# A change to a kernel

A Trainium2 kernel in raw Bass. Each change is traced through the code before it is run; then its result is given, and at the end why.

## The inputs

From the reference program:

~~~python
kernel_name = 'mk_flamingo_gated_d1_seqx_r8_7c6253'
~~~

The reference program's inputs, by name, type and shape:

~~~text
x: float32 [64, 64, 256]
ctx_2048: float32 [64, 64, 256]
pos_BxS2: int32 [64, 64]
itok_BxS_4096_4607: int32 [64, 64]
g_xattn: float32 [1]
g_ffn: float32 [1]
L0_xattn_Wq: float32 [2048, 256]
L0_xattn_Wk: float32 [512, 256]
L0_xattn_Wv: float32 [512, 256]
L0_xattn_Wo: float32 [256, 2048]
L0_xattn_q_norm_w: float32 [128]
L0_xattn_k_norm_w: float32 [128]
L0_ffn_w_router: float32 [256, 8]
L0_ffn_w_gate: float32 [8, 256, 176]
L0_ffn_w_up: float32 [8, 256, 176]
L0_ffn_w_down: float32 [8, 176, 256]
L0_ffn_ws_gate: float32 [256, 352]
L0_ffn_ws_up: float32 [256, 352]
L0_ffn_ws_down: float32 [352, 256]
~~~

## The kernel

This version passes the check below. Parts that the changes do not touch are left out, as marked.

~~~python
import concourse.bass as bass
from concourse import mybir
from contextlib import ExitStack
import numpy as np
F32 = mybir.dt.float32
F32R = mybir.dt.float32r
I32 = mybir.dt.int32
U32 = mybir.dt.uint32
BF16 = mybir.dt.bfloat16
ALU = mybir.AluOpType
ACT = mybir.ActivationFunctionType
AX = mybir.AxisListType
P = 128
B, S, D = 64, 64, 256
H, KVH, HD = 16, 4, 128
REP = H // KVH
NB = P // S
TILES = B * S // P
PAIRS = TILES // 2
DC = D // P
HALF = HD // 2
E, TOPK, F, FS = 8, 2, 176, 352
FC = -(-FS // P)
FW = FC * P
EFC = -(-F // P)
EFW = EFC * P
REST, AGAIN = F - P, P // 2
STRIDE = B * S + P
PAD_TILES = 2
PAD = (PAD_TILES + 1) * P
QUAD = 4
SLOTS = -(-(TOPK * TILES + E - 1) // QUAD) * QUAD
TURNS = SLOTS // 2
EARLY = 12
RING = 8
ROUTED_RING = 4
ROUTED_SCALE = 2.5
SCALE = float(np.float32(1.0) / np.sqrt(np.float32(HD)))
RMS_EPS, LN_EPS = 1e-6, 1e-5
TWO_PI = (6.28125, 0.0019350051879882812, 2 * np.pi - 6.28125 - 0.0019350051879882812)
ROUND = 1.5 * 2.0 ** 23
PI_BELOW = 3.1415925
PASSES = ((0, 0), (0, 1), (1, 0))
HI, LO = 0, 1
def need(eng, sem, count):
    if not isinstance(count, int) or count > 0:
        eng.wait_ge(sem, count)
def walk(eng, body, pairs=PAIRS, start=1):
    for i in range(start):
        body(i, i == 0, False)
    with eng.Fori(start, pairs - 1) as i:
        body(i, False, False)
    body(pairs - 1, False, True)
def flamingo(nc, x, ctxT, posx, posc, invf, g_xattn, g_ffn, q_w, k_w, wq, wkv, wo, wr, wg, wd, out):
    ctx = ExitStack()
    with ctx:
        cursor = [-(-nc.sbuf_base // 64) * 64]
        def sb(name, shape, dt, at=None):
            size = int(np.prod(shape[1:])) * mybir.dt.size(dt)
            where = cursor if at is None else at
            t = nc.alloc_sbuf_tensor_at(name, shape, dt, offset=where[0])
            where[0] += -(-size // 64) * 64
            return t
        def parts(name, shape, at=None):
            return [sb(f"{name}_{p}", shape, F32R, at) for p in ("hi", "lo")]
# ... lines 66 to 69 left out
        eps_rms = sb("eps_rms", [P, 8], F32)
        eps_ln = sb("eps_ln", [P, 1], F32)
        half_pi = sb("half_pi", [P, 1], F32)
        expert_no = sb("expert_no", [P, E], F32)
        ln_stats = sb("ln_stats", [P, 6], F32)
        ln_mv = sb("ln_mv", [P, 2, 2], F32)
        ln_ve = sb("ln_ve", [P, 2], F32)
        ln_rstd = sb("ln_rstd", [P, 2], F32)
        ln2_stats = sb("ln2_stats", [P, 6], F32)
        ln2_mv = sb("ln2_mv", [P, 2], F32)
        ln2_ve = sb("ln2_ve", [P, 1], F32)
        ln2_rstd = sb("ln2_rstd", [P, 1], F32)
        wr_raw = sb("wr_raw", [P, DC, E], F32)
        wr_both = sb("wr", [P, DC, 2, E], F32R)
        wr_s = [wr_both[:, :, a, :] for a in (HI, LO)]
        stage_at = list(cursor)
        GU, DN = 2 * FS + 2 * E * F, FC + E * EFC
        wg_at = list(cursor)
        wg_raw = sb("wg_raw", [P, DC, GU], F32)
        wd_at = list(cursor)
        wd_raw = sb("wd_raw", [P, DN, D], F32)
        wg_lo = sb("wg_lo", [P, DC, GU], F32R, wg_at)
        wd_lo = sb("wd_lo", [P, DN, D], F32R, wd_at)
        wq_raw = sb("wq_raw", [P, DC, H * HD], F32, stage_at)
        wkv_raw = sb("wkv_raw", [P, DC, KVH, 2 * HD], F32, stage_at)
        wo_raw = sb("wo_raw", [P, H, D], F32, stage_at)
        assert stage_at[0] <= cursor[0] and EFC == 2 and REST <= AGAIN
        stage_end = cursor[0]
        phase_at = list(cursor)
        wq_s = parts("wq", [P, DC, H * HD])
        wkv_s = parts("wkv", [P, DC, KVH, 2 * HD])
        phase_end = cursor[0]
        wo_at = list(cursor)
        wo_s = parts("wo", [P, H, D])
        wo_end = cursor[0]
        turn_at = list(cursor)
        w_cos = sb("w_cos", [P, 3, 2, HALF], F32)
        w_sin = sb("w_sin", [P, 3, 2, HALF], F32)
        trig_raw = [sb(f"trig_raw{p}", [P, 3, 2, HALF], F32) for p in range(2)]
        cos_w = [sb(f"cos_w{p}", [P, 3, 2, HALF], F32) for p in range(2)]
        sin_w = [sb(f"sin_w{p}", [P, 3, 2, HALF], F32) for p in range(2)]
        turn_end = cursor[0]
        routed_at = list(cursor)
        x_in = [sb(f"x_in{p}", [P, D], F32) for p in range(2)]
        x_res = [sb(f"x_res{p}", [P, D], F32) for p in range(2)]
        x1_out = [sb(f"x1_out{p}", [P, D], F32) for p in range(2)]
        ctx_raw = [sb(f"ctx_raw{p}", [P, DC, P], F32) for p in range(2)]
        x_n = sb("x_n", [P, D], F32)
        routed_end = cursor[0]
        ring_at = list(cursor)
        kv_in = [parts(f"kv_in{p}", [P, DC, 4, S]) for p in range(2)]
        ring_end = cursor[0]
        free_at = list(cursor)
        junk = sb("junk", [P, REP + NB, HD], BF16)
        qk_ms = [sb(f"qk_ms{p}", [P, REP + NB], F32) for p in range(2)]
        qk_me = sb("qk_me", [P, REP + NB], F32)
        qk_r = [sb(f"qk_r{p}", [P, REP + NB], F32) for p in range(2)]
        q_rot = [sb(f"q_rot{p}", [P, REP, HD], F32) for p in range(2)]
        q_sin = [sb(f"q_sin{p}", [P, REP, HD], F32) for p in range(2)]
        k_rot = [sb(f"k_rot{p}", [P, NB, HD], F32) for p in range(2)]
        k_sin = [sb(f"k_sin{p}", [P, NB, HD], F32) for p in range(2)]
        v_s = [sb(f"v{g}", [P, NB, HD], F32) for g in range(KVH)]
        early_at = list(cursor)
        qT = sb("qT", [P, NB, REP, S], F32)
        kT = sb("kT", [P, NB, P], F32)
        probs = sb("probs", [P, REP, P], F32)
        pT = sb("pT", [P, NB, REP * S], F32)
        aT = parts("aT", [P, REP, NB, S])
        early_end = cursor[0]
        row_max = sb("row_max", [P, REP], F32)
        neg_max = [sb(f"neg_max{p}", [P, REP], F32) for p in range(2)]
        row_sum = [sb(f"row_sum{p}", [P, REP], F32) for p in range(2)]
        row_inv = [sb(f"row_inv{p}", [P, REP], F32) for p in range(2)]
        late_at = list(cursor)
        free_end = cursor[0]
        CH = 8
        NCH = 2 * TILES // CH
        X0 = NCH // 2
        turn_p = sb("turn_p", [P, CH, HALF], F32, stage_at)
        pos_f = sb("pos_f", [P, 2 * TILES], F32, stage_at)
        sincos = [sb(f"sincos{c}", [P, CH, 2, HALF], F32,
                     early_at if c in (0, X0) else stage_at if c == 2 else None) for c in range(NCH)]
        invf_s = sb("invf_s", [P, HALF], F32, early_at)
        pos_i = sb("pos_i", [P, 2 * TILES], I32, early_at)
        assert early_at[0] <= early_end and cursor[0] <= nc.sbuf_usable_end, (early_at, early_end, cursor)
        wg_s = [sb("wg_hi", [P, DC, GU], F32R, phase_at), wg_lo]
        wd_s = [sb("wd_hi", [P, DN, D], F32R, phase_at), wd_lo]
        assert phase_at[0] <= phase_end and stage_at[0] <= stage_end, (phase_at, phase_end, stage_at, stage_end)
        y_n = [sb(f"y_n{p}", [P, D], F32, late_at) for p in range(2)]
        yT_both = [sb(f"yT{p}", [P, 2, DC, P], F32R, late_at) for p in range(2)]
        yT = [[yT_both[p][:, a, :, :] for a in (HI, LO)] for p in range(2)]
        below = sb("below", [P, P], F32R, late_at)
        ones = sb("ones", [P, P], F32R, late_at)
        below_f = sb("below_f", [P, P], F32, late_at)
        zeros = sb("zeros", [P, D], F32, late_at)
        logits = sb("logits", [P, E], F32, late_at)
        top_v = sb("top_v", [P, 8], F32, late_at)
        top_i = sb("top_i", [P, 8], U32, late_at)
        top_f = sb("top_f", [P, TOPK], F32, late_at)
        lead = sb("lead", [P, 1], F32, late_at)
        lead_t = sb("lead_t", [P, 1], F32, late_at)
        share = sb("share", [P, TOPK], F32, late_at)
        pick = sb("pick", [P, TOPK, E], F32, late_at)
        mask = sb("mask", [P, E], F32R, late_at)
        seen = sb("seen", [P, E], F32R, late_at)
        ranked = sb("ranked", [P, TOPK, E], F32, late_at)
        rank = sb("rank", [P, TOPK], F32, late_at)
        row_f = sb("row_f", [P, TOPK], F32, late_at)
        row_i = [sb(f"row_i{p}", [P, TOPK], I32, late_at) for p in range(2)]
        w_all = sb("w_all", [P, TILES, TOPK], F32, late_at)
        e_all = sb("e_all", [P, TILES, TOPK], F32, late_at)
        rank_all = sb("rank_all", [P, TILES, TOPK], F32, late_at)
        count = sb("count", [P, E], F32, late_at)
        first_pad = sb("first_pad", [P, E], I32, late_at)
        full = sb("full", [P, E], F32, late_at)
        upto = [sb(f"upto{n}", [P, E], F32, late_at) for n in range(4)]
        slot_no = sb("slot_no", [P, SLOTS], F32, late_at)
        s_expert, s_first, s_valid, s_row, s_a, s_b = [sb(n, [P, SLOTS], F32, late_at) for n in (
            "s_expert", "s_first", "s_valid", "s_row", "s_a", "s_b")]
        slot_expert = sb("slot_expert", [P, SLOTS], I32, late_at)
        slot_row = sb("slot_row", [P, SLOTS], I32, late_at)
        yS_both = [sb(f"yS{r}", [P, 2, DC, P], F32R, late_at if r < RING // 2 else ring_at) for r in range(RING)]
        yS = [[yS_both[r][:, a, :, :] for a in (HI, LO)] for r in range(RING)]
        assert late_at[0] <= nc.sbuf_usable_end and ring_at[0] <= ring_end, (late_at, ring_at, ring_end)
        past = sb("past", [P, SLOTS, E], F32, free_at)
        past_w = sb("past_w", [P, SLOTS, E], F32, free_at)
        at_e = sb("at_e", [P, TILES * TOPK, E], F32, free_at)
        at_w = sb("at_w", [P, TILES * TOPK, E], F32, free_at)
        at_s = sb("at_s", [P, TILES * TOPK], F32, free_at)
        at_f = sb("at_f", [P, TILES * TOPK], F32, free_at)
        at_all = sb("at_all", [P, TILES, TOPK], I32, free_at)
        s_in = [sb(f"s_in{p}", [P, D], F32, free_at) for p in range(2)]
        sT = [parts(f"sT{p}", [P, DC, P], free_at) for p in range(2)]
        s_silu = [sb(f"s_silu{p}", [P, F], F32, free_at) for p in range(2)]
        s_hid = [sb(f"s_hid{p}", [P, EFW], F32, free_at) for p in range(2)]
        s_hT = [parts(f"s_hT{p}", [P, EFC, P], free_at) for p in range(2)]
        s_out = [sb(f"s_out{p}", [P, D], F32, free_at) for p in range(2)]
        x1_all = sb("x1_all", [P, TILES, D], F32, wo_at)
        silu = [sb(f"silu{p}", [P, FS], F32, turn_at) for p in range(2)]
        hid = [sb(f"hid{p}", [P, FW], F32, turn_at) for p in range(2)]
        hT = parts("hT", [P, FC, P], turn_at)
        o_out = [sb(f"o_out{p}", [P, D], F32, turn_at) for p in range(2)]
        routed = [[sb(f"routed{r}{j}", [P, D], F32, routed_at) for j in range(TOPK)] for r in range(ROUTED_RING)]
        assert wo_at[0] <= wo_end and turn_at[0] <= turn_end and routed_at[0] <= routed_end, (
            wo_at, wo_end, turn_at, turn_end, routed_at, routed_end)
        assert free_at[0] <= free_end, (free_at, free_end)
        trig = nc.dram_tensor("trig_scratch", (2, TILES, P, 2, HALF), F32, kind="Internal").ap()
        x1_dram = nc.dram_tensor("x1_scratch", (TILES, P, D), F32, kind="Internal").ap()
        yT_dram = nc.dram_tensor("yT_scratch", (TILES, P, 2 * D), F32, kind="Internal").ap()
        xs_dram = nc.dram_tensor("xs_scratch", (E * STRIDE, D), F32, kind="Internal").ap()
        ys_dram = nc.dram_tensor("ys_scratch", (SLOTS * P, D), F32, kind="Internal").ap()
        def bank(name):
            return ctx.enter_context(nc.psum_tensor(name, [P, 512], F32))
        b_q, b_kv, b_qT, b_kT, b_sc, b_pT, b_aT, b_o = [
            bank(n) for n in ("b_q", "b_kv", "b_qT", "b_kT", "b_sc", "b_pT", "b_aT", "b_o")]
        b_count = b_pT
        b_sg, b_shT, b_sT, b_sy = [b_q, b_kv], [b_qT, b_kT], [b_sc, b_pT], [b_aT, b_o]
        b_early, b_late = (b_q, b_kv, b_qT, b_sc), (b_q, b_sc, b_pT, b_aT)
        def sem(name):
            return ctx.enter_context(nc.semaphore(name))
        ld_pos, ld_const, ld_wq, ld_wkv, ld_w2 = map(sem, ("ld_pos", "ld_const", "ld_wq", "ld_wkv", "ld_w2"))
        ld_wo = [sem(f"ld_wo{n}") for n in range(2)]
        ld_x, ld_ctx, ld_trig, ld_res, ld_slot = [[sem(f"{n}{p}") for p in range(2)] for n in (
            "ld_x", "ld_ctx", "ld_trig", "ld_res", "ld_slot")]
        ld_yS = [sem(f"ld_yS{r}") for r in range(RING // 2)]
        ld_routed = [sem(f"ld_routed{r}") for r in range(ROUTED_RING)]
        ld_x1 = [sem(f"ld_x1_{q}") for q in range(2)]
        ld_wr, st_yT, st_xs, st_pad = map(sem, ("ld_wr", "st_yT", "st_xs", "st_pad"))
        st_trig_first, st_trig = map(sem, ("st_trig_first", "st_trig"))
        st_x1, st_ys, st_out = [[sem(f"{n}{p}") for p in range(2)] for n in ("st_x1", "st_ys", "st_out")]
        consts_set, pos_ready, wsin_ready, sin_ready, gates_ready = map(sem, (
            "consts_set", "pos_ready", "wsin_ready", "sin_ready", "gates_ready"))
        step_v, angle_v, step_p, angle_p = map(sem, ("step_v", "angle_v", "step_p", "angle_p"))
        abs_ready = sem("abs_ready")
        w_hi, w_lo, wo_lo = map(sem, ("w_hi", "w_lo", "wo_lo"))
        q_done, kv_done, qT_done, kT_done, sc_done, pT_done, aT_done, o_done, xT_done = map(sem, (
            "q_done", "kv_done", "qT_done", "kT_done", "sc_done", "pT_done", "aT_done", "o_done", "xT_done"))
        q_sq, k_sq, q_out, exp_done, pT_out, aT_hi, x_hi, ctx_hi = map(sem, (
            "q_sq", "k_sq", "q_out", "exp_done", "pT_out", "aT_hi", "x_hi", "ctx_hi"))
        (v_out, k_out, k_turned, q_turned, max_found, max_ready, inv_ready, aT_lo, stats_done, ln_var,
         x_normed, x_lo, ctx_lo, x1_ready) = map(sem, (
             "v_out", "k_out", "k_turned", "q_turned", "max_found", "max_ready", "inv_ready", "aT_lo",
             "stats_done", "ln_var", "x_normed", "x_lo", "ctx_lo", "x1_ready"))
        p_normed, p_normed2, me_done, r_ready, q_summed, q_ready, k_ready, ve_done, rstd_ready, \
            cos_ready, sin_w_ready = map(sem, (
                "p_normed", "p_normed2", "me_done", "r_ready", "q_summed", "q_ready", "k_ready",
                "ve_done", "rstd_ready", "cos_ready", "sin_w_ready"))
        (wr_hi, wr_lo, below_set, below_cut, below_ready, stats2, var2, ve2_done, rstd2_ready, y_normed, yT_done, yT_hi,
         yT_lo, lg_done, lg_copied, top_found, lead_ready, idx_found, lead_done, top_copied, share_ready, pick_ready,
         w_ready, mask_ready, rk_done, rk_read, seen_ready, rank_ready, row_f_ready, row_ready) = map(sem, (
             "wr_hi", "wr_lo", "below_set", "below_cut", "below_ready", "stats2", "var2", "ve2_done", "rstd2_ready",
             "y_normed", "yT_done", "yT_hi", "yT_lo", "lg_done", "lg_copied", "top_found", "lead_ready", "idx_found",
             "lead_done", "top_copied", "share_ready", "pick_ready", "w_ready", "mask_ready", "rk_done", "rk_read",
             "seen_ready", "rank_ready", "row_f_ready", "row_ready"))
        (w2_hi, wg_lo_done, wd_lo_done, counts_done, early_read, table_step, tables_ready) = map(
            sem, ("w2_hi", "wg_lo_done", "wd_lo_done", "counts_done", "early_read", "table_step", "tables_ready"))
        sT_done, sT_hi, sT_lo, sg_done, s_silu_done, s_hid_ready, shT_done, shT_hi, shT_lo, sy_done, s_out_ready = map(
            sem, ("sT_done", "sT_hi", "sT_lo", "sg_done", "s_silu_done", "s_hid_ready", "shT_done", "shT_hi", "shT_lo",
                  "sy_done", "s_out_ready"))
        (gate_done, up_done, silu_done, pad_done, hid_ready, hT_done, hT_hi, hT_lo, y_done, shared_ready, mix_step,
         out_ready) = map(sem, (
             "gate_done", "up_done", "silu_done", "pad_done", "hid_ready", "hT_done", "hT_hi", "hT_lo", "y_done",
             "shared_ready", "mix_step", "out_ready"))
        SPLITS, WO_SPLITS = 4 + 2, 4
        N_CONST = 11
        block = ctx.enter_context(nc.Block())
        def split_pieces():
            for c in range(4):
                yield tuple(w[:, :, 512 * c:512 * c + 512] for w in (wq_raw, *wq_s)) + (ld_wq,)
                if c == 0:
                    for d in range(DC):
                        yield tuple(w[:, d, :, :] for w in (wkv_raw, *wkv_s)) + (ld_wkv,)
            for c in range(4):
                yield tuple(w[:, 4 * c:4 * c + 4, :] for w in (wo_raw, *wo_s)) + (ld_wo[c // 2],)
        QUERY_SPLITS = (1, 4, 5, 6)
        KV_SPLITS = 3
        WG_PIECES = [(c, o) for o in range(2 * FS, GU, 2 * FS) for c in range(DC)] + [(c, 0) for c in range(DC)]
        WD_PIECES = [(o, o + 2 * EFC) for o in range(FC, DN, 2 * EFC)] + [(0, FC)]
        SHARED_G, SHARED_D = (8, 9), 4
        W2_ORDER = [("g", n) for n in SHARED_G] + [("d", SHARED_D)] + [("g", n) for n in range(4)]
        for n in range(4):
            W2_ORDER += [("d", n)] + [("g", m) for m in range(4 + 2 * n, min(6 + 2 * n, 8))]
        first_late = [t for t in range(EARLY, TILES)]
        MIX_ORDER = [t for pair in zip(range(EARLY), first_late) for t in pair] + first_late[EARLY:]
        def banks(t):
            gate, up, hT_bank, y = b_early if t < EARLY else b_late
            return gate, up, hT_bank, b_o if 6 <= t < EARLY else y
        def mixes(t):
            def by(j):
                return min(TILES, max(0, (7 * j - 15) // 5))
            j = t - EARLY
            return range(by(j), TILES if t == TILES else by(j + 1))
        def w2_piece(kind, n):
            if kind == "g":
                c, o = WG_PIECES[n]
                return tuple(w[:, c, o:o + 2 * FS] for w in (wg_raw, *wg_s))
            a, b = WD_PIECES[n]
            return tuple(w[:, a:b, :] for w in (wd_raw, *wd_s))
        def angle_steps(nce, chunks, spare, link, settle, done):
            shape = [P, CH, HALF]
            def each(step):
                for c in chunks:
                    link(step(c, sincos[c][:, :, 1, :], sincos[c][:, :, 0, :]), len(chunks))
            each(lambda c, a, turn: nce.tensor_tensor(
                a, pos_f[:, c * CH:(c + 1) * CH].unsqueeze(2).to_broadcast(shape),
                invf_s[:].unsqueeze(1).to_broadcast(shape), ALU.mult))
            each(lambda c, a, turn: nce.tensor_scalar(turn, a, 1 / (2 * np.pi), ROUND, ALU.mult, ALU.add))
            each(lambda c, a, turn: nce.tensor_scalar(turn, turn, 1.0, -ROUND, ALU.mult, ALU.add))
            for part in TWO_PI:
                if spare is None:
                    each(lambda c, a, turn: nce.scalar_tensor_tensor(out=a, in0=turn, scalar=-part, in1=a, op0=ALU.mult,
                                                                     op1=ALU.add))
                else:
                    each(lambda c, a, turn: nce.tensor_scalar(spare, turn, -part, 0.0, ALU.mult, ALU.add))
                    each(lambda c, a, turn: nce.tensor_tensor(a, a, spare, ALU.add))
            for n, c in enumerate(chunks):
                if n == 1:
                    settle()
                a = sincos[c][:, :, 1, :]
                nce.tensor_scalar(a, a, PI_BELOW, -PI_BELOW, ALU.min, ALU.max).then_inc(done, 1)
        CHUNKS_V = (0, X0, 1, X0 + 1, 3, X0 + 3)
        CHUNKS_P = (2, X0 + 2)
        @block.sync
        def _(sp):
            sp.dma_start(pos_i[:, 0:TILES], posc).then_inc(ld_pos, 16)
            sp.dma_start(pos_i[:, TILES:2 * TILES], posx).then_inc(ld_pos, 16)
            sp.dma_start(invf_s[:], invf).then_inc(ld_pos, 16)
            def load_inputs(t, p):
                need(sp, x_normed, t - 1)
                sp.dma_start(x_in[p][:], x[bass.ds(t, 1), :, :].rearrange("a p n -> p (a n)")).then_inc(ld_x[p], 16)
                need(sp, ctx_lo, t - 1)
                sp.dma_start(ctx_raw[p][:], ctxT[bass.ds(t, 1), :, :, :].rearrange("a p c n -> p (a c) n")) \
                  .then_inc(ld_ctx[p], 16)
            def load_trig(t, p):
                need(sp, sin_w_ready, t - 1)
                t_x = trig[1, bass.ds(t, 1), :, :, :].rearrange("a p c n -> p (a c n)")
                t_c = trig[0, bass.ds(t, 1), :, :, :].rearrange("a p c n -> p (a c n)")
                sp.dma_start(trig_raw[p][:, 0, :, :].rearrange("p c n -> p (c n)"), t_x).then_inc(ld_trig[p], 16)
                for b in range(NB):
                    first, second = (t_c, t_x) if b == 0 else (t_x, t_c)
                    sp.dma_start(trig_raw[p][0:S, 1 + b, :, :].rearrange("p c n -> p (c n)"),
                                 first[b * S:(b + 1) * S, :]).then_inc(ld_trig[p], 16)
                    sp.dma_start(trig_raw[p][S:P, 1 + b, :, :].rearrange("p c n -> p (c n)"),
                                 second[b * S:(b + 1) * S, :]).then_inc(ld_trig[p], 16)
            load_inputs(0, 0)
            sp.dma_start(wq_raw[:], wq).then_inc(ld_wq, 16)
            sp.dma_start(wkv_raw[:], wkv).then_inc(ld_wkv, 16)
            for n, w in ((0, q_w), (1, k_w), (2, k_w)):
                row = w.rearrange("(a n) -> a n", a=1)
                sp.dma_start(w_cos[:, n, :, :].rearrange("p a b -> p (a b)"),
                             row.to_broadcast([P, HD])).then_inc(ld_const, 16)
# ... lines 361 to 365 left out
            sp.dma_start(wr_raw[:], wr).then_inc(ld_wr, 16)
            sp.dma_start(wo_raw[:, 0:H // 2, :], wo[:, 0:H // 2, :]).then_inc(ld_wo[0], 16)
            def load_residual(t, p):
                need(sp, x1_ready, t - 1)
                sp.dma_start(x_res[p][:], x[bass.ds(t, 1), :, :].rearrange("a p n -> p (a n)")).then_inc(ld_res[p], 16)
            def store_x1(t, p):
                need(sp, x1_ready, t + 1)
                sp.dma_start(x1_dram[bass.ds(t, 1), :, :].rearrange("a p n -> p (a n)"), x1_out[p][:]) \
                  .then_inc(st_x1[p], 16)
            def store_yT(t, p):
                need(sp, yT_lo, t + 1)
                sp.dma_start(yT_dram[bass.ds(t, 1), :, :].rearrange("a p n -> p (a n)"),
                             yT_both[p][:].rearrange("p a c n -> p (a c n)").bitcast(F32)).then_inc(st_yT, 16)
# ... lines 379 to 390 left out
            def load_x1(q):
                some = (slice(0, X1_SPLIT), slice(X1_SPLIT, TILES))[q]
                sp.dma_start(x1_all[:, some, :], x1_dram[some, :, :].rearrange("t p n -> p t n")).then_inc(ld_x1[q], 16)
            sp.wait_ge(st_trig_first, 16 * 2)
            load_trig(0, 0)
            load_inputs(1, 1)
            sp.dma_start(wo_raw[:, H // 2:H, :], wo[:, H // 2:H, :]).then_inc(ld_wo[1], 16)
            def pair(i, first, last):
                for p in range(2):
# ... lines 400 to 406 left out
                        for r in range(RING // 2):
                            load_yS(r)
                    if isinstance(i, int) and i == 1:
                        w, raw = ((wg, wg_raw), (wd, wd_raw))[p]
                        sp.dma_start(raw[:], w).then_inc(ld_w2, 16)
                    if not (first and p == 0):
                        store_x1(t - 1, 1 - p)
                        store_yT(t - 1, 1 - p)
                if first:
                    sp.wait_ge(w_lo, SPLITS)
                    sp.wait_ge(wo_lo, WO_SPLITS)
                    sp.wait_ge(st_trig, 16 * (NCH - 2))
            walk(sp, pair, start=2)
            for t in range(RING // 2, RING):
                load_yS(t)
            sp.wait_ge(tables_ready, 1)
            sp.wait_ge(st_xs, 16 * TOPK * (TILES - PAD_TILES))
            for e in range(E):
                n_e = sp.value_load(first_pad[0:1, e:e + 1], min_val=0, max_val=(TILES - PAD_TILES) * P)
                sp.dma_start(xs_dram[bass.ds(n_e + e * STRIDE, PAD), :].rearrange("(a p) n -> p a n", p=P),
                             zeros[:].unsqueeze(1).to_broadcast([P, PAD // P, D])).then_inc(st_pad, 16)
            sp.wait_ge(o_done, 4 * TILES)
            for p in range(2):
                sp.wait_ge(st_x1[p], 16 * (PAIRS - 1))
            load_x1(0)
            store_x1(TILES - 1, 1)
            store_yT(TILES - 1, 1)
            for p in range(2):
                sp.wait_ge(st_x1[p], 16 * PAIRS)
            load_x1(1)
            for t in range(RING, 2 * RING):
                load_yS(t)
            sp.wait_ge(tables_ready, 2)
            sp.wait_ge(st_xs, 16 * TOPK * TILES)
            def load_slot(m, p):
                row = sp.value_load(slot_row[0:1, bass.ds(m, 1)], min_val=0, max_val=E * STRIDE - P)
                need(sp, sT_done, m - 1)
                sp.dma_start(s_in[p][:], xs_dram[bass.ds(row, P), :]).then_inc(ld_slot[p], 16)
            load_slot(0, 0)
            load_slot(1, 1)
            for t in range(2 * RING, EARLY + RING):
                load_yS(t)
            def slots(i, first, last):
                for p in range(2):
                    m = 2 * i + p
                    if not last:
                        load_slot(m + 2, p)
            walk(sp, slots, TURNS, start=2)
            def store_out(m):
                sp.wait_ge(out_ready, m + 1)
                sp.dma_start(out[MIX_ORDER[m], :, :], o_out[m % 2][:]).then_inc(st_out[m % 2], 16)
            for t in range(EARLY + RING, TILES):
                load_yS(t)
                for m in mixes(t - RING):
                    store_out(m)
            for t in range(TILES - RING, TILES + 1):
                for m in mixes(t):
                    store_out(m)
            for p in range(2):
                sp.wait_ge(st_out[p], 16 * PAIRS)
        @block.gpsimd
        def _(pool):
            nc.gpsimd.memset(ident[:], 0.0).then_inc(consts_set, 1)
            nc.gpsimd.memset(minus_half[:], -0.5).then_inc(consts_set, 1)
            nc.gpsimd.memset(eps_rms[:], RMS_EPS).then_inc(consts_set, 1)
            nc.gpsimd.memset(eps_ln[:], LN_EPS).then_inc(consts_set, 1)
            nc.gpsimd.memset(half_pi[:], np.pi / 2).then_inc(consts_set, 1)
            nc.gpsimd.iota(expert_no[:], pattern=[[1, E]], base=0, channel_multiplier=0,
                           allow_small_or_imprecise_dtypes=True).then_inc(consts_set, 1)
            pool.wait_ge(consts_set, 6)
            nc.gpsimd.affine_select(out=ident[:], in_=ident[:], compare_op=ALU.not_equal, fill=1.0, base=0,
                                    pattern=[[-1, P]], channel_multiplier=1).then_inc(consts_set, 1)
            steps = [0]
            def link(ins, chunks):
                steps[0] += 1
                ins.then_inc(step_p, 1)
                pool.wait_ge(step_p, steps[0])
            def angles(c):
                angle_steps(nc.gpsimd, (c,), turn_p[:], link, None, angle_p)
            def cos_table(i, p):
                pool.wait_ge(ld_trig[p], 80 * (i + 1))
                nc.gpsimd.tensor_tensor(cos_w[p][:], trig_raw[p][:, :, 0:1, :].to_broadcast([P, 3, 2, HALF]), w_cos[:],
                                        ALU.mult).then_inc(cos_ready, 1)
            def sin_table(p):
                nc.gpsimd.tensor_tensor(sin_w[p][:], trig_raw[p][:, :, 1:2, :].to_broadcast([P, 3, 2, HALF]), w_sin[:],
                                        ALU.mult).then_inc(sin_w_ready, 1)
            def layer_rstd(t, p):
                need(pool, ln_var, t + 1)
                nc.gpsimd.tensor_tensor(ln_ve[:, p:p + 1], ln_mv[:, p, 1:2], eps_ln[:], ALU.add).then_inc(ve_done, 1)
                need(pool, ve_done, t + 1)
                nc.gpsimd.tensor_tensor(ln_rstd[:, p:p + 1], ln_ve[:, p:p + 1], minus_half[:, 0:1], ALU.pow) \
                  .then_inc(rstd_ready, 1)
            def scales(n, g):
                need(pool, q_sq, n + 1)
                need(pool, k_sq, n + 1)
                nc.gpsimd.tensor_tensor(qk_me[:], qk_ms[g % 2][:], eps_rms[:, 0:REP + NB], ALU.add).then_inc(me_done, 1)
                need(pool, me_done, n + 1)
                nc.gpsimd.tensor_tensor(qk_r[g % 2][:], qk_me[:], minus_half[:, 0:REP + NB], ALU.pow).then_inc(r_ready, 1)
            def query_sum(n, g):
                need(pool, q_turned, n + 1)
                nc.gpsimd.tensor_tensor(q_rot[g % 2][:], q_rot[g % 2][:], q_sin[g % 2][:], ALU.add) \
                  .then_inc(q_summed, 1)
                need(pool, q_summed, n + 1)
                nc.gpsimd.tensor_tensor(q_rot[g % 2][:], q_rot[g % 2][:],
                                        qk_r[g % 2][:, 0:REP].unsqueeze(2).to_broadcast([P, REP, HD]), ALU.mult) \
                  .then_inc(q_ready, 1)
            def key_sum(n, g):
                need(pool, k_turned, n + 1)
                nc.gpsimd.tensor_tensor(k_rot[g % 2][:], k_rot[g % 2][:], k_sin[g % 2][:], ALU.add) \
                  .then_inc(k_ready, 1)
            def layer_rstd2(t):
                need(pool, var2, t + 1)
                nc.gpsimd.tensor_tensor(ln2_ve[:], ln2_mv[:, 1:2], eps_ln[:], ALU.add).then_inc(ve2_done, 1)
                need(pool, ve2_done, t + 1)
                nc.gpsimd.tensor_tensor(ln2_rstd[:], ln2_ve[:], minus_half[:, 0:1], ALU.pow).then_inc(rstd2_ready, 1)
            def scatter(t, p, j):
                nc.gpsimd.indirect_dma_start(out=xs_dram[:, :],
                                             out_offset=bass.IndirectOffsetOnAxis(ap=row_i[p][:, j:j + 1], axis=0),
                                             in_=y_n[p][:], in_offset=None).then_inc(st_xs, 16)
            layer_rstd(0, 0)
            pool.wait_ge(pos_ready, 1)
            for c in CHUNKS_P[:2]:
                angles(c)
            pool.wait_ge(wsin_ready, 1)
            cos_table(0, 0)
            sin_table(0)
            def wo_lo_part(n):
                raw, hi, lo, loaded = list(split_pieces())[n]
                pool.wait_ge(w_hi, n + 1)
                nc.gpsimd.tensor_tensor(lo, raw, hi.bitcast(F32), ALU.subtract).then_inc(wo_lo, 1)
            wo_lo_part(SPLITS)
            scales(0, 0)
            query_sum(0, 0)
            wo_lo_part(SPLITS + 1)
            key_sum(0, 0)
            def pair(i, first, last):
                for u in range(2 * KVH):
                    p, g = divmod(u, KVH)
                    t, n = 2 * i + p, 8 * i + u
                    end = last and p == 1
                    if not (end and g == 3):
                        scales(n + 1, g + 1)
                        query_sum(n + 1, g + 1)
                        if g == 1 and not first:
                            need(pool, row_ready, t - 1)
                        if g == 2 and not first:
                            need(pool, st_xs, 32 * (t - 2) + 16)
                        if g == 3 and not first:
                            need(pool, st_xs, 32 * (t - 1))
                        key_sum(n + 1, g + 1)
                    if g in (1, 2) and not first:
                        scatter(t - 2, p, g - 1)
                    if g == 0 and not end:
                        cos_table(i + p, 1 - p)
                        layer_rstd(t + 1, 1 - p)
                    if g == 2 and not end:
                        sin_table(1 - p)
                    if g == 1 and not (first and p == 0):
                        layer_rstd2(t - 1)
                    if first and u == KVH:
                        pool.wait_ge(below_set, 1)
                        nc.gpsimd.affine_select(out=below_f[:], in_=below_f[:], compare_op=ALU.is_gt, fill=0.0, base=0,
                                                pattern=[[1, P]], channel_multiplier=-1).then_inc(below_cut, 1)
                        nc.gpsimd.iota(slot_no[:], pattern=[[1, SLOTS]], base=0, channel_multiplier=0,
                                       allow_small_or_imprecise_dtypes=True).then_inc(below_cut, 1)
            walk(pool, pair)
            def down_lo(n):
                pool.wait_ge(w2_hi, W2_ORDER.index(("d", n)) + 1)
                raw, hi, lo = w2_piece("d", n)
                nc.gpsimd.tensor_tensor(lo, raw, hi.bitcast(F32), ALU.subtract).then_inc(wd_lo_done, 1)
            down_lo(SHARED_D)
            pool.wait_ge(st_xs, 16 * TOPK * (TILES - 2))
            pool.wait_ge(st_pad, 16 * E)
            pool.wait_ge(row_ready, TILES - 1)
            scatter(TILES - 2, 0, 0)
            layer_rstd2(TILES - 1)
            pool.wait_ge(st_xs, 16 * (TOPK * (TILES - 2) + 1))
            scatter(TILES - 2, 0, 1)
            for n in range(2):
                down_lo(n)
            pool.wait_ge(st_xs, 16 * TOPK * (TILES - 1))
            pool.wait_ge(row_ready, TILES)
            scatter(TILES - 1, 1, 0)
            down_lo(2)
            pool.wait_ge(st_xs, 16 * (TOPK * (TILES - 1) + 1))
            scatter(TILES - 1, 1, 1)
            down_lo(3)
            pool.wait_ge(tables_ready, 3)
            for p in range(2):
                pool.wait_ge(st_ys[p], 16 * TURNS)
            def gather(m):
                r, t = m % ROUTED_RING, MIX_ORDER[m]
                if m >= ROUTED_RING:
                    pool.wait_ge(out_ready, m - ROUTED_RING + 1)
                for j in range(TOPK):
                    nc.gpsimd.indirect_dma_start(out=routed[r][j][:], out_offset=None, in_=ys_dram[:, :],
                                                 in_offset=bass.IndirectOffsetOnAxis(ap=at_all[:, t, j:j + 1], axis=0)) \
                      .then_inc(ld_routed[r], 16)
            for m in range(TILES):
                gather(m)
        @block.scalar
        def _(act):
            act.wait_ge(consts_set, 6)
            nc.scalar.activation(gates[:, 0:1], half_pi[:], ACT.Sin)
            turns = [0]
            def tables(c):
                if c in CHUNKS_V:
                    act.wait_ge(angle_v, CHUNKS_V.index(c) + 1)
                else:
                    act.wait_ge(angle_p, CHUNKS_P.index(c) + 1)
                turns[0] += 1
                cos, sin = sincos[c][:, :, 0, :], sincos[c][:, :, 1, :]
                nc.scalar.activation(cos, sin, ACT.Abs).then_inc(abs_ready, 1)
                nc.scalar.activation(sin, sin, ACT.Sin)
                act.wait_ge(abs_ready, turns[0])
                nc.scalar.activation(cos, cos, ACT.Sin, bias=half_pi[:], scale=-1.0).then_inc(sin_ready, 1)
                act.wait_ge(sin_ready, turns[0])
                src, t0 = divmod(c * CH, TILES)
                act.dma_start(trig[src, t0:t0 + CH, :, :, :].rearrange("t p c n -> p t (c n)"),
                              sincos[c][:].rearrange("p t c n -> p t (c n)")) \
                   .then_inc(st_trig_first if c in (0, X0) else st_trig, 16)
            pieces = list(split_pieces())
            def split_hi(some):
                for raw, hi, lo, loaded in some:
                    act.wait_ge(loaded, 16)
                    nc.scalar.activation(hi, raw, ACT.Copy).then_inc(w_hi, 1)
            def key_squares(n, g):
                need(act, kv_done, n + 1)
                kv = b_kv[:].rearrange("p (b w n) -> p b w n", b=NB, w=2)
                nc.scalar.activation(v_s[g % KVH][:], kv[:, :, 1, :], ACT.Copy).then_inc(v_out, 1)
                for b in range(NB):
                    last = nc.scalar.activation(junk[:, REP + b, :], kv[:, b, 0, :], ACT.Square, scale=HD ** -0.5,
                                                accum_out=qk_ms[g % 2][:, REP + b:REP + b + 1])
                last.then_inc(k_sq, 1)
            def query_squares(n, g):
                need(act, q_done, n + 1)
                for h in range(REP):
                    last = nc.scalar.activation(junk[:, h, :], b_q[:, h * HD:(h + 1) * HD], ACT.Square, scale=HD ** -0.5,
                                                accum_out=qk_ms[g % 2][:, h:h + 1])
                last.then_inc(q_sq, 1)
            def queries_out(n, g):
                need(act, qT_done, n + 1)
                nc.scalar.activation(qT[:].rearrange("p b h s -> p h b s"),
                                     b_qT[:].rearrange("p (h b s) -> p h b s", h=REP, b=NB), ACT.Copy).then_inc(q_out, 1)
            def probs_out(n, g):
                need(act, pT_done, n + 1)
                nc.scalar.activation(pT[:].rearrange("p b n -> p (b n)"), b_pT[:], ACT.Copy).then_inc(pT_out, 1)
            def exponentials(n, g):
                need(act, pT_done, n)
                need(act, max_ready, n + 1)
                for j in range(REP):
                    last = nc.scalar.activation(probs[:, j, :], b_sc[:, j * P:(j + 1) * P], ACT.Exp,
                                                bias=neg_max[g % 2][:, j:j + 1], scale=SCALE,
                                                accum_out=row_sum[g % 2][:, j:j + 1])
                last.then_inc(exp_done, 1)
            def normalize_first(n, g):
                need(act, inv_ready, n + 1)
                nc.scalar.activation(probs[:, 0, :], probs[:, 0, :], ACT.Copy, scale=row_inv[g % 2][:, 0:1]) \
                  .then_inc(p_normed, 1)
            def attended_hi(n, g):
                need(act, aT_done, n + 1)
                nc.scalar.activation(aT[HI][:].rearrange("p h b s -> p b h s"),
                                     b_aT[:].rearrange("p (b h s) -> p b h s", b=NB, h=REP), ACT.Copy) \
                  .then_inc(aT_hi, 1)
            def context_hi(t, i, p):
                act.wait_ge(ld_ctx[p], 16 * (i + 1))
                nc.scalar.activation(kv_in[p][HI][:, :, 0::3, :], ctx_raw[p][:].rearrange("p c (b s) -> p c b s", b=NB),
                                     ACT.Copy).then_inc(ctx_hi, 1)
            def normed_hi(t, p):
                need(act, xT_done, t + 1)
                nc.scalar.activation(kv_in[p][HI][:, :, 1:3, :],
                                     b_kT[:, DC * P:2 * DC * P].rearrange("p (c b s) -> p c b s", c=DC, b=NB), ACT.Copy) \
                  .then_inc(x_hi, 1)
            def split2_hi(count):
                for name in [next(pieces2) for _ in range(count)]:
                    raw, hi, lo = w2_piece(*name)
                    nc.scalar.activation(hi, raw, ACT.Copy).then_inc(w2_hi, 1)
            pieces2 = iter(W2_ORDER)
            def tokens_hi(t, p):
                need(act, yT_done, t + 1)
                need(act, st_yT, 16 * t)
                nc.scalar.activation(yT[p][HI][:].rearrange("p c n -> p (c n)"), b_kT[:, D:2 * D], ACT.Copy) \
                  .then_inc(yT_hi, 1)
            def lead_tanh(t):
                need(act, lead_ready, t + 1)
                nc.scalar.activation(lead_t[:], lead[:], ACT.Tanh, scale=0.5).then_inc(lead_done, 1)
            split_hi(pieces[0:1])
            tables(0)
            context_hi(0, 0, 0)
            tables(X0)
            split_hi(pieces[1:3])
            normed_hi(0, 0)
            split_hi(pieces[3:6])
            tables(2)
# ... lines 701 to 749 left out
            def silu_gate(t):
                act.wait_ge(gate_done, t + 1)
                need(act, hid_ready, t - 1)
                nc.scalar.activation(silu[t % 2][:], banks(t)[0][:, 0:FS], ACT.Silu).then_inc(silu_done, 1)
            def hidden_hi(t):
                act.wait_ge(hT_done, t + 1)
                need(act, y_done, t)
                nc.scalar.activation(hT[HI][:].rearrange("p c n -> p (c n)"), banks(t)[2][:, 0:FW], ACT.Copy) \
                  .then_inc(hT_hi, 1)
# ... lines 759 to 784 left out
            def slot_hi(m, p):
                need(act, sT_done, m + 1)
                nc.scalar.activation(sT[p][HI][:].rearrange("p c n -> p (c n)"), b_sT[p][:, 0:D], ACT.Copy) \
                  .then_inc(sT_hi, 1)
            def slot_silu(m, p):
                need(act, sg_done, m + 1)
                nc.scalar.activation(s_silu[p][:], b_sg[p][:, 0:F], ACT.Silu).then_inc(s_silu_done, 1)
            def slot_hidden_hi(m, p):
                need(act, shT_done, m + 1)
                nc.scalar.activation(s_hT[p][HI][:].rearrange("p c n -> p (c n)"), b_shT[p][:, 0:EFW], ACT.Copy) \
                  .then_inc(shT_hi, 1)
# ... lines 796 to 824 left out
        def _(dve):
# ... lines 826 to 829 left out
            def link(ins, chunks):
                steps[0] += 1
                ins.then_inc(step_v, 1)
                dve.wait_ge(step_v, steps[0] - chunks + 1)
            def settle():
                dve.wait_ge(step_v, steps[0])
            def angles(*chunks):
                angle_steps(nc.vector, chunks, None, link, settle, angle_v)
            pieces = list(enumerate(split_pieces()))
            def split_lo(some):
                for n, (raw, hi, lo, loaded) in some:
                    dve.wait_ge(w_hi, n + 1)
                    nc.vector.tensor_tensor(lo, raw, hi.bitcast(F32), ALU.subtract) \
                      .then_inc(w_lo if n < SPLITS else wo_lo, 1)
            def layer_stats(t, i, p):
                dve.wait_ge(ld_x[p], 16 * (i + 1))
                nc.vector.bn_stats(ln_stats[:], x_in[p][:]).then_inc(stats_done, 1)
            def layer_var(p):
                nc.vector.bn_aggr(ln_mv[:, p, :], ln_stats[:]).then_inc(ln_var, 1)
            def normalize_x(t, p):
                need(dve, rstd_ready, t + 1)
                nc.vector.tensor_scalar(x_n[:], x_in[p][:], ln_mv[:, p, 0:1], ln_rstd[:, p:p + 1], ALU.subtract,
                                        ALU.mult).then_inc(x_normed, 1)
            def context_lo(t, p):
                need(dve, ctx_hi, t + 1)
                nc.vector.tensor_tensor(kv_in[p][LO][:, :, 0::3, :], ctx_raw[p][:].rearrange("p c (b s) -> p c b s", b=NB),
                                        kv_in[p][HI][:, :, 0::3, :].bitcast(F32), ALU.subtract).then_inc(ctx_lo, 1)
            def normed_lo(t, p):
                need(dve, x_hi, t + 1)
                nc.vector.tensor_tensor(kv_in[p][LO][:, :, 1:3, :],
                                        b_kT[:, DC * P:2 * DC * P].rearrange("p (c b s) -> p c b s", c=DC, b=NB),
                                        kv_in[p][HI][:, :, 1:3, :].bitcast(F32), ALU.subtract).then_inc(x_lo, 1)
# ... lines 862 to 885 left out
            def keys_out(n, g):
                need(dve, kT_done, n + 1)
                nc.vector.tensor_copy(kT[:].rearrange("p b n -> p (b n)"), b_kT[:, 0:NB * P]).then_inc(k_out, 1)
            def score_max(n, g):
                need(dve, sc_done, n + 1)
                nc.vector.tensor_reduce(row_max[:], b_sc[:].rearrange("p (j n) -> p j n", j=REP), AX.X, ALU.max) \
                  .then_inc(max_found, 1)
                need(dve, max_found, n + 1)
                nc.vector.tensor_scalar(neg_max[g % 2][:], row_max[:], -SCALE, None, ALU.mult).then_inc(max_ready, 1)
# ... lines 895 to 901 left out
            def attended_lo(n, g):
                need(dve, aT_hi, n + 1)
                nc.vector.tensor_tensor(aT[LO][:].rearrange("p h b s -> p b h s"),
                                        b_aT[:].rearrange("p (b h s) -> p b h s", b=NB, h=REP),
                                        aT[HI][:].bitcast(F32).rearrange("p h b s -> p b h s"), ALU.subtract) \
                  .then_inc(aT_lo, 1)
# ... lines 908 to 914 left out
            def layer_stats2(t, p):
                need(dve, x1_ready, t + 1)
                nc.vector.bn_stats(ln2_stats[:], x1_out[p][:]).then_inc(stats2, 1)
            def layer_var2():
                nc.vector.bn_aggr(ln2_mv[:], ln2_stats[:]).then_inc(var2, 1)
            def normalize_y(t, p):
                need(dve, rstd2_ready, t + 1)
                nc.vector.tensor_scalar(y_n[p][:], x1_out[p][:], ln2_mv[:, 0:1], ln2_rstd[:], ALU.subtract,
                                        ALU.mult).then_inc(y_normed, 1)
            def tokens_lo(t, p):
                need(dve, yT_hi, t + 1)
                nc.vector.tensor_tensor(yT[p][LO][:].rearrange("p c n -> p (c n)"), b_kT[:, D:2 * D],
                                        yT[p][HI][:].rearrange("p c n -> p (c n)").bitcast(F32), ALU.subtract) \
                  .then_inc(yT_lo, 1)
            def copy_logits(t):
                need(dve, lg_done, t + 1)
                nc.vector.tensor_reduce(logits[:], b_kT[:, D:D + 2 * E].rearrange("p (a e) -> p e a", a=2), AX.X,
                                        ALU.add).then_inc(lg_copied, 1)
            def top_two(t):
                nc.vector.max(top_v[:], logits[:]).then_inc(top_found, 1)
                need(dve, top_found, t + 1)
                nc.vector.tensor_tensor(lead[:], top_v[:, 0:1], top_v[:, 1:2], ALU.subtract).then_inc(lead_ready, 1)
                nc.vector.max_index(top_i[:], top_v[:], logits[:]).then_inc(idx_found, 1)
            def of_tile(a, t):
                return a[:, bass.ds(t, 1), :].rearrange("p a j -> p (a j)")
# ... lines 940 to 964 left out
            def read_ranks(t):
                need(dve, rk_done, t + 1)
                nc.vector.tensor_tensor(ranked[:], pick[:], b_kT[:, D:D + E].unsqueeze(1).to_broadcast([P, TOPK, E]),
                                        ALU.mult).then_inc(rk_read, 1)
                nc.vector.tensor_tensor(seen[:], seen[:].bitcast(F32), mask[:].bitcast(F32), ALU.add) \
                  .then_inc(seen_ready, 1)
            pieces2 = iter([name for name in W2_ORDER if name[0] == "g"])
            def split2_lo(count):
                for name in [next(pieces2) for _ in range(count)]:
                    raw, hi, lo = w2_piece(*name)
                    dve.wait_ge(w2_hi, W2_ORDER.index(name) + 1)
                    nc.vector.tensor_tensor(lo, raw, hi.bitcast(F32), ALU.subtract).then_inc(wg_lo_done, 1)
# ... lines 977 to 997 left out
            def hidden(t):
                dve.wait_ge(silu_done, t + 1)
                dve.wait_ge(up_done, t + 1)
                need(dve, hT_done, t - 1)
                nc.vector.tensor_tensor(hid[t % 2][:, 0:FS], silu[t % 2][:], banks(t)[1][:, 0:FS], ALU.mult) \
                  .then_inc(hid_ready, 1)
            def hidden_lo(t):
                dve.wait_ge(hT_hi, t + 1)
                nc.vector.tensor_tensor(hT[LO][:].rearrange("p c n -> p (c n)"), banks(t)[2][:, 0:FW],
                                        hT[HI][:].rearrange("p c n -> p (c n)").bitcast(F32), ALU.subtract) \
                  .then_inc(hT_lo, 1)
            def add_shared(t):
                dve.wait_ge(y_done, t + 1)
                dve.wait_ge(ld_x1[t // 24], 16)
                nc.vector.scalar_tensor_tensor(out=x1_all[:, t, :], in0=banks(t)[3][:, 0:D], scalar=gates[:, 1:2],
                                               in1=x1_all[:, t, :], op0=ALU.mult, op1=ALU.add).then_inc(shared_ready, 1)
            def first_sum(m):
                r, t = m % ROUTED_RING, MIX_ORDER[m]
                dve.wait_ge(ld_routed[r], 16 * TOPK * (m // ROUTED_RING + 1))
                dve.wait_ge(shared_ready, t + 1)
                nc.vector.scalar_tensor_tensor(out=x1_all[:, t, :], in0=routed[r][0][:], scalar=w_all[:, t, 0:1],
                                               in1=x1_all[:, t, :], op0=ALU.mult, op1=ALU.add).then_inc(mix_step, 1)
            def second_sum(m):
                r, t = m % ROUTED_RING, MIX_ORDER[m]
                dve.wait_ge(mix_step, m + 1)
                need(dve, st_out[m % 2], 16 * (m // 2))
                nc.vector.scalar_tensor_tensor(out=o_out[m % 2][:], in0=routed[r][1][:], scalar=w_all[:, t, 1:2],
                                               in1=x1_all[:, t, :], op0=ALU.mult, op1=ALU.add).then_inc(out_ready, 1)
            def pair(i, first, last):
# ... lines 1027 to 1146 left out
            def then(ins):
                steps2[0] += 1
                ins.then_inc(table_step, 1)
                dve.wait_ge(table_step, steps2[0])
            V = nc.vector
# ... lines 1152 to 1189 left out
            def slot_lo(m, p):
                need(dve, sT_hi, m + 1)
                nc.vector.tensor_tensor(sT[p][LO][:].rearrange("p c n -> p (c n)"), b_sT[p][:, 0:D],
                                        sT[p][HI][:].rearrange("p c n -> p (c n)").bitcast(F32), ALU.subtract) \
                  .then_inc(sT_lo, 1)
# ... lines 1195 to 1247 left out
            def normed_x_T(t, p):
                need(pe, x_normed, t + 1)
                for c in range(DC):
                    last = nc.tensor.transpose(b_kT[:, (DC + c) * P:(DC + c + 1) * P], x_n[:, c * P:(c + 1) * P],
                                               ident[:])
                last.then_inc(xT_done, 1)
# ... lines 1254 to 1297 left out
            def probs_T(n, g):
                need(pe, p_normed, n + 1)
                need(pe, p_normed2, n + 1)
                for j in range(REP):
                    last = nc.tensor.transpose(b_pT[:, j * P:(j + 1) * P], probs[:, j, :], ident[:])
                last.then_inc(pT_done, 1)
# ... lines 1304 to 1372 left out
            def tokens_T(t, p):
                need(pe, y_normed, t + 1)
                for c in range(DC):
                    last = nc.tensor.transpose(b_kT[:, D + c * P:D + (c + 1) * P], y_n[p][:, c * P:(c + 1) * P], ident[:])
                last.then_inc(yT_done, 1)
# ... lines 1378 to 1387 left out
            def ranks(t):
                need(pe, mask_ready, t + 1)
                need(pe, seen_ready, t + 1)
                nc.tensor.matmul(b_kT[:, D:D + E], below[:], mask[:], start=True, stop=False)
                nc.tensor.matmul(b_kT[:, D:D + E], ones[:], seen[:], start=False, stop=True).then_inc(rk_done, 1)
# ... lines 1393 to 1406 left out
            def shared_hidden_T(t):
                pe.wait_ge(hid_ready, t + 1)
                need(pe, hT_lo, t)
                for c in range(FC):
                    last = nc.tensor.transpose(banks(t)[2][:, c * P:(c + 1) * P], hid[t % 2][:, c * P:(c + 1) * P], ident[:])
                last.then_inc(hT_done, 1)
# ... lines 1413 to 1468 left out
            def slot_T(m, i, p):
                pe.wait_ge(ld_slot[p], 16 * (i + 1))
                for c in range(DC):
                    last = nc.tensor.transpose(b_sT[p][:, c * P:(c + 1) * P], s_in[p][:, c * P:(c + 1) * P], ident[:])
                last.then_inc(sT_done, 1)
            expert = [pe.alloc_register(f"expert{q}") for q in range(QUAD)]
            expert_down = [pe.alloc_register(f"expert_down{r}") for r in range(3)]
            def keep_experts():
                for r in range(3):
                    pe.reg_mov(expert_down[r], expert[QUAD - 3 + r])
            def load_experts(k):
                pe.reg_load(expert, slot_expert[0:1, bass.ds(QUAD * k, QUAD)])
# ... lines 1481 to 1490 left out
            def slot_hidden_T(m, p):
                need(pe, s_hid_ready, m + 1)
                for c in range(EFC):
                    last = nc.tensor.transpose(b_shT[p][:, c * P:(c + 1) * P], s_hid[p][:, c * P:(c + 1) * P], ident[:])
                last.then_inc(shT_done, 1)
# ... lines 1496 to 1549 left out
def kernel(x, ctx_2048, pos_BxS2, itok_BxS_4096_4607, g_xattn, g_ffn, L0_xattn_Wq, L0_xattn_Wk, L0_xattn_Wv,
# ... lines 1551 to 1555 left out
    def arr(a):
        return np.asarray(a)
    def chunked(w):
        return w.reshape(DC, P, -1).transpose(1, 0, 2)
# ... lines 1560 to 1568 left out
    ins = {
# ... lines 1570 to 1577 left out
        "wkv": chunked(wkv.reshape(D, KVH * 2 * HD)).reshape(P, DC, KVH, 2 * HD),
        "wo": arr(L0_xattn_Wo).T.reshape(H, P, D).transpose(1, 0, 2),
        "wr": chunked(arr(L0_ffn_w_router)),
        "wg": chunked(np.concatenate(gu, 1)),
# ... lines 1582 to 1585 left out
    for name, a in ins.items():
        arrays[f"in_{name}"] = np.ascontiguousarray(a)
        aps.append(nc.dram_tensor(f"in_{name}", a.shape, mybir.dt.from_np(a.dtype), kind="ExternalInput").ap())
    out = nc.dram_tensor("out", (TILES, P, D), F32, kind="ExternalOutput").ap()
# ... lines 1590 to 1593 left out
~~~

## The check

Each version is built for the chip and then run in the instruction-level simulator with its race detector on. The run must end, and the outputs must be finite and agree with the reference within bounds. A version can fail by a data race, a semaphore race, a deadlock, NaN or inf, wrong values, a read of memory that it has not written, or a refusal by the build. The simulator fills memory that was never written with NaN and refuses most reads of bytes that still belong to an earlier tile.

## Change 1, to the kernel above

~~~diff
--- before.py
+++ after.py
@@ -549,10 +549,6 @@
                         query_sum(n + 1, g + 1)
                         if g == 1 and not first:
                             need(pool, row_ready, t - 1)
-                        if g == 2 and not first:
-                            need(pool, st_xs, 32 * (t - 2) + 16)
-                        if g == 3 and not first:
-                            need(pool, st_xs, 32 * (t - 1))
                         key_sum(n + 1, g + 1)
                     if g in (1, 2) and not first:
                         scatter(t - 2, p, g - 1)
~~~

### Trace

1. The diff has one hunk, in `pair` on the gpsimd queue. It removes `need(pool, st_xs, 32 * (t - 2) + 16)` at g == 2 and `need(pool, st_xs, 32 * (t - 1))` at g == 3. It touches semaphore `st_xs` and, through it, the `scatter` DMAs, which read `y_n[p]` and `row_i[p]` and write `xs_dram`. No buffer, shape or index changes.

2. Counts. `TILES` is 64*64/128 = 32 and `PAIRS` is 16. The waits and `scatter(t - 2, p, g - 1)` are active once `first` is false, so from t = 2. Each scatter adds 16 to `st_xs`. Tile s brings the total to 32s+16 after its j = 0 scatter and to 32s+32 after j = 1.
   - t = 2: scatter(0,0,0) at g = 1, old wait 16 at g = 2, scatter(0,0,1), old wait 32 at g = 3.
   - t = 4: the old waits are 80 and 96, which cover tile 2.
   - t = 31: the old g = 2 wait is 944; g = 3 is skipped because `end` holds.

   So every scatter used to finish before the next was issued, with the loop tail covered by `pool.wait_ge(st_xs, 16 * TOPK * (TILES - 2))` = 960.

3. Could a remaining wait on `st_xs` now be met by the wrong increments? After the loop, 30 tiles have issued 60 scatters, a total of 960, and the pool waits for exactly 960. The sync queue also waits 16*2*30 = 960. The scatters of tile 30 come only after `st_pad` reaches 16*E, and those pad stores follow the 960 wait on the sync queue. The later waits, 976, 992, 1008 and 1024, each equal the total issued by then. The printed waits need every increment issued so far, so no false meeting shows here.

4. Is `y_n[p]` still protected from being overwritten while a scatter reads it? The writer is `normalize_y(t, p)` on the vector queue:
   `need(dve, rstd2_ready, t + 1)`, then `nc.vector.tensor_scalar(y_n[p][:], x1_out[p][:], ...)`.
   It waits on no store semaphore itself. `rstd2_ready` comes from `layer_rstd2(t)`, which the pool runs in trip t+1 at g = 1.
   Take tile 4, p = 0. In trip t = 4 the pool issues scatter(2,0,0) at g = 1 and scatter(2,0,1) at g = 2, both with `in_=y_n[0][:]`. In the passing code it then waited for 96 at g = 3. In trip 5, at g = 1, `layer_rstd2(4)` raises `rstd2_ready` to 5, and the vector engine overwrites `y_n[0]`. The 96 wait on the pool therefore reached the vector engine through `rstd2_ready`. Now the pool only issues the two DMAs and goes on.

5. Does pool program order close this? An indirect DMA's issue is not its completion; the Trainium skill's DMA page makes the completion semaphore, at its full increment, the evidence that a transfer has landed. `layer_rstd2(4)` waits on `var2` and `ve2_done`, neither of which a scatter raises. The neighbour `need(pool, row_ready, t - 1)` is raised on the vector side and says nothing of the scatter. `tokens_hi` waits on `st_yT`, a different store. So the read of `y_n[0]` by scatter tile 2 and the write by `normalize_y(4, 0)` have no order in the printed lines. The same holds for tile 3 with tile 5, and up to tile 28 with tile 30, all inside the loop.

6. `row_i[p]` is also read by the scatter as its offsets and rewritten two tiles later. Its writer lies in `rows_of_tokens`, which is left out, so that place stays undecided.

7. What of `xs_dram`? Scatter(2,0,0) and scatter(2,0,1) now may be in flight together, and so may scatter(3,1,0). All name `out=xs_dram[:, :]`. The same skill page says two DMAs through the same engine or queue are not ordered. The actual rows are meant to be distinct, since the two picks of a token go to different experts and ranks differ, so values would survive; but an ordering check that takes the whole target as written would flag the pair as early as t = 2.

8. Does anything hang or become illegal? Only waits are removed, so no new wait can block, and no operand or allocation changes. In time the scatter may often finish before the overwrite, roughly a trip later, so wrong values are only possible.

9. Ranking: the missing order between the scatter's read of `y_n[p]` and the vector write two tiles later holds on every schedule, with unordered writes into `xs_dram` possibly reported even earlier. Both are memory accesses without an order, which the race detector should report before any value comparison. Forecast: a data race.

Verdict before the run: it fails with a data race (chance of passing: 5 in 100).

### Result

The version failed with a data race.

~~~text
RaceCondition: Single-core race (core 0)
WRITE(y_n0_146) without proper synchronization with prior op READ(y_n0_146) that updates st_xs to 32, but this WRITE only waited on st_xs >= 0. The prior op is SDMA packets on SWDGE queue 0 (qPoolDynamic) engines 0,1,2,3,4,5,6,7,8,9,10,11,12,13,14,15 (#1 on engine 0).
Prior Instruction I-1178 :  PL DMACopy out=[dt.float32@xs_scratch_set:[[256, 33792], [1, 256]]] in=[dt.float32@y_n0_146_set:[[256, 128], [1, 256]], dt.int32@row_i0_167_set+1:[[2, 128], [1, 1]], R[Pool_last_index_1176]] queue=qPoolDynamic mode=Copy oob_is_err=True cce_op=AluOpType.bypass single_packet=False ant_dge_precooked=False  update:S[st_xs]+=16
Current Instruction I-3329 : DVE TensorScalarPtr wait:S[rstd2_ready]>=R[DVE_tmp_3294] out=[dt.float32@y_n0_146_set:[[256, 128], [1, 256]]] in=[dt.float32@x1_out0_92_set:[[256, 128], [1, 256]], dt.float32@ln2_mv_62_set:[[2, 128], [1, 1]], dt.float32@ln2_rstd_64_set:[[1, 128], [1, 1]]] op0=AluOpType.subtract reverse0=False op1=AluOpType.mult reverse1=False apply_transpose=False is_tensor_scalar_addr=False is_scalar_tensor_tensor=False is_tensor_tensor_scan=False negate_second_output=False  update:S[y_normed]++1
~~~

## Trying a fix

Steps 4 and 5 found this: the message's prior read of `y_n0` is `scatter(0, 0, 1)`, bringing `st_xs` to 32; the DVE write, `normalize_y(2, 0)`, waits only on `rstd2_ready`. `layer_rstd2(t - 1)` must follow `st_xs` at `32 * (t - 2)`, awaited before the next scatter adds increments.

~~~diff
--- before.py
+++ after.py
@@ -550,4 +550,5 @@
                         if g == 1 and not first:
                             need(pool, row_ready, t - 1)
+                            need(pool, st_xs, 32 * (t - 2))
                         key_sum(n + 1, g + 1)
                     if g in (1, 2) and not first:
~~~

At g == 1 the count equals all increments issued so far, so none is uncounted, and `rstd2_ready` carries the order to `normalize_y`. Trip 3 waits for 32 and trip 31 for 928; the tail's 960 covers tile 31. Both removed waits stay out. The two scatters of a tile may still overlap in `xs_dram`, but the failing run passed such a pair without a report. The left-out writer of `row_i` likely follows `normalize_y`. Chance of passing: 88 in 100.

The patched version passed the check.

The run confirms that the one added wait cures the race with both removed lines out; the patched version was not run on a chip. The two scatters of a tile may now overlap. The wait has the count of the old g == 3 line one trip earlier, so scatters of successive tiles still cannot overlap. The cause's `normalize_y(2, 0)` and the forecast's remark on `row_i` rest on left-out lines.

## Why change 1 failed

The deciding rule is the Trainium skill's DMA page: a DMA's full semaphore increment shows that its data has landed, and so that its source has been read; its issue does not. Before the change, the pool's g == 3 wait in trip t came ahead of `layer_rstd2(t)` in the next trip, so the vector write was held back through `rstd2_ready`. On a chip an overwrite of `y_n` under a slow scatter could send the wrong tile's rows; not run.

The trace in hindsight. The forecast was right, by the real cause, which steps 4 and 5 found. They used tile 2 against tile 4; the message shows tile 0's second scatter, the first instance of the same pattern. Step 7, which step 9 repeats in "Both are memory accesses without an order", is not borne out for the two scatters of one tile: a check "that takes the whole target as written would flag the pair", yet the patched version leaves that pair unordered and passes. For scatters of successive tiles the patched version does not show it, since the patched version orders them. Steps 2 and 3 recount correctly: 944, 960, 976, 992, 1008, 1024. Steps 4 and 5 leaned on the left-out vector `pair`; the message settles that no `st_xs` wait ordered that write after the scatter. Step 6 stays undecided.

To carry over. When a wait on a DMA's semaphore is removed, check every later writer of what the DMA reads and every later access to what it writes, including those on another engine that were ordered only through a semaphore raised after that wait.
